# A change to a kernel

A Trainium2 kernel in raw Bass. Each change is traced through the code before it is run; then its result is given, and at the end why.

## The inputs

From the reference program:

~~~python
kernel_name = 'mk_adaln_d2_jaxref_r8_ace0a3'
~~~

The reference program's inputs, by name, type and shape:

~~~text
L0_attn_x: float32 [1, 1024, 512]
L0_attn_A_log: float32 [512, 16]
L0_attn_D: float32 [512]
L0_attn_x_proj_w: float32 [48, 512]
L0_attn_dt_proj_w: float32 [512, 16]
L0_attn_dt_proj_b: float32 [512]
L0_ffn_base_W: float32 [512, 512]
L0_ffn_base_b: float32 [512]
L0_ffn_router_W: float32 [15, 512]
L0_ffn_router_b: float32 [15]
L0_ffn_A: float32 [8, 16, 512]
L0_ffn_B: float32 [8, 512, 16]
L0_ffn_expert_map: int32 [15]
L0_c: float32 [1, 512]
L0_wmod: float32 [512, 3072]
L1_attn_w_attn: float32 [512, 1536]
L1_attn_b_attn: float32 [1536]
L1_attn_w_proj: float32 [512, 512]
L1_attn_b_proj: float32 [512]
L1_ffn_w_gate: float32 [1376, 512]
L1_ffn_w_up: float32 [1376, 512]
L1_ffn_w_down: float32 [512, 1376]
L1_c: float32 [1, 512]
L1_wmod: float32 [512, 3072]
~~~

## The kernel

This version passes the check below. Parts that the changes do not touch are left out, as marked.

~~~python
import math
from contextlib import ExitStack
import numpy as np
import concourse.bass as bass
from concourse import mybir
SQRT_HALF = 0.5 ** 0.5
P = 128
T, D = 1024, 512
NT, DC = T // P, D // P
HALF = 512
NS, RANK = 16, 16
E, R, NR = 8, 16, 15
NH, HD = 32, 16
GH = 4
NG = NH // GH
INTER = 1376
IC = (INTER + P - 1) // P
EPS = 1e-5
MAGIC = 12582912.0
LOW = -3e38
ATT_K = 96
ATT_R = 3
ATT_A = 24
ATT_S = ATT_K + ATT_A
ATT_ALL = ATT_S + ATT_R
PARTS_Q = (0, 0, 1, 1, 0, 2)
PARTS_K = (0, 1, 0, 1, 2, 0)
# ... lines 28 to 31 left out
ALU = mybir.AluOpType
ACT = mybir.ActivationFunctionType
AX = mybir.AxisListType.X
UNITS = (
# ... lines 36 to 41 left out
UNIT_COLS = (1024, 1024, 1024, 1024, 512)
UNIT_AT = (0, 1024, 2048, 3072, 4096)
NU = len(UNITS)
FU = NU * GH
SPIECES = tuple((i, k0, min(512, (i + 1) * P - k0)) for i in range(NT) for k0 in (0, 512) if k0 < (i + 1) * P)
NP1 = len(SPIECES)
NPG = NP1 * GH
S_FROM, S_STEP, R_AT = 0, 3, 17
def program(nc, a, out):
    ctx = ExitStack()
    with ctx:
        KB = 1024
        base = 16512
        def at(name, kb, shape, dt=F32, off=0):
            return nc.alloc_sbuf_tensor_at(name, shape, dt, offset=base + int(kb * KB) + off)
        x_tok = at("x_tok", 0, [P, NT, D])
# ... lines 58 to 62 left out
        def tiny(name, shape, dt=F32):
            n = int(np.prod(shape[1:])) * (2 if dt == BF16 else 4)
            t = nc.alloc_sbuf_tensor_at(name, shape, dt, offset=base + small[0])
            small[0] += (n + 31) // 32 * 32
            assert small[0] <= 30 * KB
            return t
# ... lines 69 to 88 left out
        F_AT, H_AT, WP_AT, G_AT = 32, 80, 96, 104
# ... lines 90 to 92 left out
        OT = at("OT", F_AT + 43, [P, T])
        hT = at("hT", H_AT, [P, DC, T])
        AO = at("AO", H_AT, [P, NT, D])
# ... lines 96 to 104 left out
        RG = G_AT + 72
        sp_log = at("sp_log", RG, [P, DC, HALF])
        sp_exp = at("sp_exp", RG + 8, [P, DC, HALF])
        sp_w = at("sp_w", RG + 16, [P, DC, HALF])
        dA = at("dA", RG, [P, DC, HALF])
        dBx = at("dBx", RG + 8, [P, DC, HALF])
        hs = at("hs", RG + 16, [P, 2, HALF])
        hC = at("hC", RG + 20, [P, 2, HALF])
        B_sb = at("B_sb", RG + 24, [P, 2, HALF])
        dtin = at("dtin", WP_AT, [RANK, T])
        BCs = at("BCs", WP_AT + 4, [96, T], BF16)
        zb = at("zb", WP_AT + 6, [P, HALF], BF16)
        mid = at("mid", WP_AT + 7, [2 * NS, HALF], BF16)
        lgt = at("lgt", RG, [P, NT, NR])
        prb = at("prb", RG + 1, [P, NT, NR])
# ... lines 120 to 131 left out
        hwT = at("hwT", G_AT + 44, [P, T])
        yst = at("yst", G_AT + 48, [P, 2, D])
        bbc = at("bbc", G_AT + 52, [P, D])
        qkf = at("qkf", G_AT + 40, [P, 2, HALF])
        qkp = at("qkp", G_AT + 44, [P, 3, 3, HALF], BF16)
        vbc = at("vbc", G_AT + 54, [P, D])
        V = at("V", G_AT + 68, [P, NT, D])
        prob = at("prob", G_AT, [P, 4608])
        stack = at("stack", G_AT + 20, [P, 2, 2, GH, T], BF16)
        negm = at("negm", G_AT + 52, [P, P], BF16)
        Vp = at("Vp", G_AT + 84, [P, 2, NT, GH, 32])
        mrow = at("mrow", G_AT + 92, [P, 2, GH, NT])
        rr = at("rr", G_AT + 92, [P, GH * NT], off=256)
        rd = at("rd", G_AT + 92, [GH * NT, P], off=512)
        r3 = at("r3", G_AT + 93, [GH * NT, 3, P], BF16)
        rec = at("rec", G_AT + 94, [P, 2, 4, GH])
        AOT = at("AOT", G_AT, [P, DC, T])
        bpc = at("bpc", G_AT + 66, [P, D])
        wd = at("wd", G_AT + 24, [P, IC, D])
        inter = at("inter", G_AT + 56, [P, IC, T])
        f_e = at("f_e", G_AT, [P, 2, HALF])
        f_r = at("f_r", G_AT + 4, [P, 2, HALF])
        f_y = at("f_y", G_AT + 8, [P, 2, HALF])
        f_s = at("f_s", G_AT + 12, [P, 2, HALF])
        f_m = at("f_m", G_AT + 16, [P, 2, HALF])
        f_a = at("f_a", G_AT + 20, [P, 2, HALF])
        ps = ctx.enter_context(nc.psum_tensor("ps", [P, 8, HALF], F32))
        parts_dram = nc.dram_tensor("parts_dram", (3, 2 * D, T), BF16, kind="Internal").ap()
        sems = {}
        def sem(name):
            if name not in sems:
                sems[name] = ctx.enter_context(nc.semaphore(name))
            return sems[name]
        for n in ("in_c in_x in_id in_misc in_l0 in_lf in_attn in_proj in_gu in_down in_att "
                  "c_exp c_silu mod_acc mod_mm mod_done negA setup "
                  "ln_ve ln_rstd ln_norm ln_tr ln_hT "
                  "xp_mm xp_dt xp_bc dt_mm sp_e sp_w sp_act sp_lo sp_dve sp_free "
                  "b_mm c_mm b_evac da_done dbx_done scan_done st_done hc_done sum_done y_done ym yt "
                  "x0 ar_mm r_soft r_exp hw_done hw_tr hw_evac f0_mm f0_y x1 x1pre bias0 "
                  "qk_mm qk_evac qk_split v_mm v_done "
                  "s_mm m_done rr_max r_part rec_done r_rdy rt_mm rt_evac st_mm exp_done pv_done ot_evac ot_tr ao_done vp_rdy vp_init "
                  "aot_tr aot_evac pj_mm pj_y x2 x2pre bias1 "
                  "g_mm f_exp f_sgn f_y0 f_out dn_mm dn_y0 dn_sgn dn_y dn_done out_dma dchain pchain achain").split():
            sem(n)
        in_wm = [[sem(f"in_wm{l}{k}") for k in range(DC)] for l in range(2)]
        qk_wr = [sem(f"qk_wr{i}") for i in range(3)]
        stk = [[sem(f"stk{i}{a_}") for a_ in range(2)] for i in range(2)]
        rrow = [sem(f"rrow{i}") for i in range(2)]
        S = sems
        block = ctx.enter_context(nc.Block())
        def half(h):
            return slice(h * HALF, (h + 1) * HALF)
        def tile(t):
            return slice(t * P, (t + 1) * P)
        def groups(eng, body):
            body(0, 0, False)
            body(1, 1, False)
            with eng.Fori(1, NG // 2 - 1) as m:
                body(m * 2, 0, False)
                body(m * 2 + 1, 1, False)
            body(NG - 2, 0, False)
            body(NG - 1, 1, True)
        def first(g):
            return isinstance(g, int) and g == 0
        def scan_turns(eng, body):
            for h in range(2):
                body(h, 0, h == 0, False)
                with eng.Fori(1, NS // 2 - 1) as m:
                    body(h, m, False, False)
                body(h, NS // 2 - 1, False, True)
        def M_of(i):
            return min(P, INTER - (i % IC) * P)
        def sign(act, i, M):
            act.wait_ge(S["f_y0"], i + 1)
            if i >= 2:
                act.wait_ge(S["f_out"], i - 1)
            act.activation(f_s[0:M, i % 2, :], f_y[0:M, i % 2, :], ACT.Sign, scale=-1.0).then_inc(S["f_sgn"], 1)
        @block.sync
        def _(sp):
            def load(dst, src, s):
                sp.dma_start(dst, src).then_inc(s, 16)
            load(cc[:], a["c"], S["in_c"])
            load(x_tok[:], a["x"], S["in_x"])
            load(identf[:], a["ident"], S["in_id"])
            for k in range(DC):
                load(wmod[:, k, :], a["wmod0"][k * P:(k + 1) * P, :], in_wm[0][k])
            misc = [(sel[:].bitcast(U16), a["sel"]), (nA[:], a["A_log"]), (dtb[:], a["dt_b"]), (Dp[:], a["D"]),
                    (bqk[:], a["b_qk"]), (identb[:].bitcast(U16), a["identb"])]
            for dst, src in misc:
                load(dst, src, S["in_misc"])
            load(xpw[:], a["xpw"].rearrange("(k p) n -> p k n", p=P), S["in_l0"])
            load(dtw[:], a["dtw"], S["in_l0"])
            load(wbase[:], a["wbase"].rearrange("(k p) n -> p k n", p=P), S["in_lf"])
            load(war[:], a["war"].rearrange("(k p) n -> p k n", p=P), S["in_lf"])
            load(wlb[:], a["wlb"], S["in_lf"])
            load(wattn[:], a["wattn"].rearrange("(k p) n -> p k n", p=P), S["in_attn"])
            sp.wait_ge(S["mod_mm"], 1)
            for k in range(DC):
                load(wmod[:, k, :], a["wmod1"][k * P:(k + 1) * P, :], in_wm[1][k])
            sp.wait_ge(S["x0"], NT)
            for dst, src in ((lower[:], a["lower"]), (eidx[:], a["eidx"]), (emapi[:], a["emap"].partition_broadcast(P)),
                             (rb[:], a["router_b"].partition_broadcast(P)), (bbc[:], a["base_b"].partition_broadcast(P))):
                load(dst, src, S["bias0"])
            sp.wait_ge(S["mod_mm"], 2)
            load(wg[:], a["wg"].rearrange("(k p) n -> p k n", p=P), S["in_gu"])
            load(wu[:], a["wu"].rearrange("(k p) n -> p k n", p=P), S["in_gu"])
            load(wproj[:], a["wproj"].rearrange("(k p) n -> p k n", p=P), S["in_proj"])
            sp.wait_ge(S["x1"], NT)
            load(vbc[:], a["b_v"].partition_broadcast(P), S["bias1"])
            load(bpc[:], a["b_proj"].partition_broadcast(P), S["bias1"])
            for i in range(16):
                sp.wait_ge(S["qk_split"], i + 1)
                ob, h = i // 2, i % 2
                for part in range(3):
                    sp.dma_start(parts_dram[part, ob * P:(ob + 1) * P, half(h)], qkp[:, i % 3, part, :]) \
                      .then_inc(qk_wr[i % 3], 16)
            for i in range(3):
                sp.wait_ge(qk_wr[i], 16 * 3 * len(range(i, 16, 3)))
            sp.wait_ge(S["v_done"], NT)
            sp.wait_ge(S["qk_evac"], 16)
            load(negm[:].bitcast(U16), a["negm"], S["in_att"])
            for s in range(2):
                for j in range(GH):
                    load(stack[ATT_K:ATT_S, s, 0, j, :].bitcast(U16), a["qconst"], S["in_att"])
                    load(stack[ATT_S:ATT_ALL, s, 1, j, :].bitcast(U16), a["kones"], S["in_att"])
            def load_stack(g, s, a_):
                pair = slice(2 * a_, 2 * a_ + 2)
                for o, order in ((0, PARTS_Q), (1, PARTS_K)):
                    for b, part in enumerate(order):
                        src = parts_dram[part, bass.ds(g * (GH * HD) + (o * D + a_ * 2 * HD), 2 * HD), :]
                        load(stack[16 * b:16 * b + 16, s, o, pair, :],
                             src.rearrange("(h d) t -> d h t", d=HD), stk[s][a_])
                load(stack[ATT_K:ATT_S, s, 1, pair, :].bitcast(U16),
                     a["alibi"][bass.ds(g * GH + 2 * a_, 2), :, :].rearrange("h r t -> r h t"), stk[s][a_])
            def load_shift(g, s):
                sp.wait_ge(S["rt_evac"], g + 1)
                for r in range(3):
                    load(stack[ATT_S + r:ATT_S + r + 1, s, 0, :, :]
                         .rearrange("o h (i c) -> o (h i) c", c=P), r3[:, r, :], rrow[s])
# ... lines 271 to 274 left out
            def attention(g, s, last):
                if last:
                    return
                if not (isinstance(g, int) and g == 0):
                    sp.wait_ge(S["st_mm"], g * FU)
                load_stack(g + 1, 1 - s, 1)
                if not (isinstance(g, int) and g + 2 >= NG):
                    sp.wait_ge(S["st_mm"], g * FU + FU // 2)
                    load_stack(g + 2, s, 0)
                load_shift(g + 1, 1 - s)
# ... lines 285 to 289 left out
            for t in range(NT):
                sp.wait_ge(S["dn_done"], t + 1)
                sp.dma_start(out[tile(t), :], x_tok[:, t, :]).then_inc(S["out_dma"], 16)
            sp.wait_ge(S["out_dma"], 16 * NT)
        @block.gpsimd
        def _(pool):
            n = [0]
            def link(ins):
                n[0] += 1
                ins.then_inc(S["pchain"], 1)
                pool.wait_ge(S["pchain"], n[0])
# ... lines 301 to 304 left out
            def ln_rstd(l, h):
                pool.wait_ge(S["ln_ve"], 2 * l + h + 1)
                pool.tensor_tensor(rstd[:, 4 * h:4 * h + 4], veps[:, 4 * h:4 * h + 4], mhalf[:, 0:4], ALU.pow) \
                    .then_inc(S["ln_rstd"], 1)
            def pre_add(l, s, row):
                for t in range(NT):
                    pool.wait_ge(S["ln_norm"], NT * l + t + 1)
                    pool.tensor_tensor(x_tok[:, t, :], x_tok[:, t, :], row, ALU.add).then_inc(S[s], 1)
            def add_out(sy, sx, spre):
                for t in range(NT):
                    pool.wait_ge(S[sy], t + 1)
                    pool.wait_ge(S[spre], t + 1)
                    pool.tensor_tensor(x_tok[:, t, :], x_tok[:, t, :], yst[:, t % 2, :], ALU.add) \
                        .then_inc(S[sx], 1)
            ln_rstd(0, 0)
            ln_rstd(0, 1)
            for i in range(2 * DC):
                h, c = i // DC, i % DC
                if c == 0:
                    for c_ in range(DC):
                        pool.wait_ge(S["sp_e"], DC * h + c_ + 1)
                        pool.tensor_tensor(uT[:, c_, half(h)], sp_exp[:, c_, :], uT[:, c_, half(h)], ALU.subtract) \
                            .then_inc(S["sp_lo"], 1)
                pool.wait_ge(S["sp_dve"], i + 1)
                link(pool.tensor_tensor(dtT[:, c, half(h)], dtT[:, c, half(h)], sp_log[:, c, :], ALU.add))
                pool.tensor_tensor(uT[:, c, half(h)], dtT[:, c, half(h)], hT[:, c, half(h)], ALU.mult) \
                    .then_inc(S["sp_free"], 1)
            pool.wait_ge(S["sp_free"], 2 * DC)
            def scan(h, m, first_, last):
                for o in range(2):
                    N = m * 2 + (16 * h + o)
                    pool.wait_ge(S["b_evac"], N + 1)
                    for c in range(DC):
                        if not (first_ and o == 0):
                            pool.wait_ge(S["scan_done"], N * DC + (c - 3))
                        pool.tensor_tensor(dBx[:, c, :], uT[:, c, half(h)], B_sb[:, o, :], ALU.mult) \
                            .then_inc(S["dbx_done"], 1)
# ... lines 342 to 351 left out
            pool.wait_ge(S["v_done"], NT)
            link(pool.memset(Vp[:, :, :, :, HD:32], 0.0))
            link(pool.memset(Vp[:, :, :, :, HD:HD + 1], 1.0))
            pool.wait_ge(S["in_att"], 16 * (1 + 2 * 2 * GH))
            pool.wait_ge(S["in_misc"], 16 * 6)
            def values(g, s):
                if not (isinstance(g, int) and g < 2):
                    pool.wait_ge(S["pv_done"], g * FU - FU)
                pool.tensor_copy(Vp[:, s, :, :, 0:HD],
                                 V[:, :, bass.ds(g * (GH * HD), GH * HD)]
                                 .rearrange("p t (h d) -> p t h d", d=HD)).then_inc(S["vp_rdy"], 1)
            values(0, 0)
            def attention(g, s, last):
                if last:
                    return
                values(g + 1, 1 - s)
            groups(pool, attention)
            add_out("pj_y", "x2", "x2pre")
            ln_rstd(3, 0)
            ln_rstd(3, 1)
        @block.scalar
        def _(act):
            n = [0]
            def link(ins):
                n[0] += 1
                ins.then_inc(S["achain"], 1)
                act.wait_ge(S["achain"], n[0])
            A_ = act.activation
            act.wait_ge(S["in_c"], 16)
            A_(ce[:], cc[:], ACT.Exp, scale=-1.0).then_inc(S["c_exp"], 1)
            def ln_out(l, layer, jshift, jscale):
                for h in range(2):
                    act.wait_ge(S["ln_tr"], NT * l + 4 * h + 4)
                    if h == 0:
                        act.wait_ge(S["mod_done"], layer + 1)
                    for c in range(DC):
                        A_(hT[:, c, half(h)], ps[:, 4 * h + c, :], ACT.Identity,
                           scale=modc[:, layer, jscale, c:c + 1], bias=modc[:, layer, jshift, c:c + 1]) \
                            .then_inc(S["ln_hT"], 1)
            act.wait_ge(S["in_misc"], 16 * 6)
            A_(nA[:], nA[:], ACT.Exp).then_inc(S["negA"], 1)
            ln_out(0, 0, 0, 1)
            for h in range(2):
                for c in range(DC):
                    i = DC * h + c
                    act.wait_ge(S["dt_mm"], i + 1)
                    if h:
                        act.wait_ge(S["sp_free"], c + 1)
                    link(A_(sp_log[:, c, :], ps[:, 4 * h + c, :], ACT.Abs, bias=dtb[:, c:c + 1]))
                    link(A_(sp_exp[:, c, :], sp_log[:, c, :], ACT.Exp, scale=-1.0))
                    A_(uT[:, c, half(h)], sp_exp[:, c, :], ACT.Square, scale=SQRT_HALF).then_inc(S["sp_e"], 1)
                for c in range(DC):
                    act.wait_ge(S["sp_w"], DC * h + c + 1)
                    A_(sp_log[:, c, :], sp_w[:, c, :], ACT.Ln).then_inc(S["sp_act"], 1)
            act.wait_ge(S["sp_free"], 2 * DC)
            act.wait_ge(S["negA"], 2)
            def scan(h, m, first_, last):
                for o in range(2):
                    N = m * 2 + (16 * h + o)
                    act.wait_ge(S["b_mm"], N + 1)
                    if not first_:
                        act.wait_ge(S["dbx_done"], N * DC - 4)
                    A_(B_sb[:, o, :], ps[:, 6 + o, :], ACT.Copy).then_inc(S["b_evac"], 1)
                    for c in range(DC):
                        if not (first_ and o == 0):
                            act.wait_ge(S["scan_done"], N * DC + (c - 3))
                        A_(dA[:, c, :], dtT[:, c, half(h)], ACT.Exp,
                           scale=nA[:, bass.ds(m * 2 + (o + c * NS), 1)]).then_inc(S["da_done"], 1)
            scan_turns(act, scan)
            ln_out(1, 0, 3, 4)
            act.wait_ge(S["r_soft"], 1)
            A_(prb[:], lgt[:], ACT.Exp).then_inc(S["r_exp"], 1)
            for b in range(2):
                act.wait_ge(S["hw_tr"], 4 * b + 4)
                A_(hwT[:, half(b)], ps[:, b, :], ACT.Copy).then_inc(S["hw_evac"], 1)
            ln_out(2, 1, 0, 1)
            for i in range(16):
                act.wait_ge(S["qk_mm"], i + 1)
                if i >= 2:
                    act.wait_ge(S["qk_split"], i - 1)
                A_(qkf[:, i % 2, :], ps[:, i % 4, :], ACT.Identity, bias=bqk[:, i // 2:i // 2 + 1],
                   scale=1.0 / HD if i < 8 else 1.0).then_inc(S["qk_evac"], 1)
            def attention(g, s, last):
                for f in range(FU):
                    u = f % NU
                    act.wait_ge(S["st_mm"], g * FU + (f + 1))
                    if not (first(g) and f < NU):
                        act.wait_ge(S["pv_done"], g * FU + (f - NU + 1))
                    b0 = 2 + 2 * (f % 2)
                    nb = UNIT_COLS[u] // HALF
                    A_(prob[:, UNIT_AT[u]:UNIT_AT[u] + UNIT_COLS[u]].rearrange("p (b c) -> p b c", b=nb),
                       ps[:, b0:b0 + nb, :], ACT.Exp).then_inc(S["exp_done"], 1)
                act.wait_ge(S["pv_done"], g * FU + FU)
                if not first(g):
                    act.wait_ge(S["ot_tr"], g * 2)
                for b in range(2):
                    A_(OT[:, half(b)], ps[:, 6 + b, :], ACT.Copy).then_inc(S["ot_evac"], 1)
            groups(act, attention)
            for h in range(2):
                act.wait_ge(S["aot_tr"], 4 * h + 4)
                for c in range(DC):
                    A_(AOT[:, c, half(h)], ps[:, 4 * h + c, :], ACT.Copy).then_inc(S["aot_evac"], 1)
            ln_out(3, 1, 3, 4)
            for i in range(2 * IC):
                ib, s = i % IC, i % 2
                M = min(P, INTER - ib * P)
                act.wait_ge(S["g_mm"], i + 1)
                if i >= 2:
                    act.wait_ge(S["f_y0"], i - 1)
                A_(f_e[0:M, s, :], ps[0:M, 2 * s, :], ACT.Exp, scale=-1.0).then_inc(S["f_exp"], 1)
                if i >= 1:
                    sign(act, i - 1, M_of(i - 1))
            sign(act, 2 * IC - 1, M_of(2 * IC - 1))
            for t in range(NT):
                act.wait_ge(S["dn_y0"], t + 1)
                if t >= 2:
                    act.wait_ge(S["dn_y"], t - 1)
                A_(f_s[:, t % 2, :], f_y[:, t % 2, :], ACT.Sign, scale=-1.0).then_inc(S["dn_sgn"], 1)
        @block.tensor
        def _(pe):
            mm = pe.matmul
            def ln_transpose(l, h):
                for t in range(4 * h, 4 * h + 4):
                    pe.wait_ge(S["ln_norm"], NT * l + t + 1)
                    for c in range(DC):
                        ins = pe.transpose(ps[:, 4 * h + c, (t % 4) * P:(t % 4 + 1) * P],
                                           xn[:, t % 2, c * P:(c + 1) * P], identf[:])
                    ins.then_inc(S["ln_tr"], 1)
            def modulations(layer, cols, rows, bank):
                pe.wait_ge(S["mod_acc"], layer + 1)
                for j in cols:
                    for c in range(DC):
                        mm(ps[:, bank, j * DC + c:j * DC + c + 1], wmod[:, 0, j * D + c * P:j * D + (c + 1) * P],
                           ones[:, 0:1], start=True, stop=True)
                for r, j in enumerate(rows):
                    ins = mm(ps[:, bank + 1 + r, :], ones[:], wmod[:, 0, j * D:(j + 1) * D], start=True, stop=True)
                ins.then_inc(S["mod_mm"], 1)
            pe.wait_ge(S["in_id"], 16)
            pe.wait_ge(S["setup"], 3)
            ln_transpose(0, 0)
            modulations(0, (0, 1, 2, 3, 4), (5,), 6)
            pe.wait_ge(S["mod_done"], 1)
            ln_transpose(0, 1)
            pe.wait_ge(S["in_l0"], 32)
            for h in range(2):
                pe.wait_ge(S["ln_hT"], 4 * h + 4)
                for k in range(DC):
                    ins = mm(ps[0:64, 4 * h, :], xpw[:, k, :], hT[:, k, half(h)], start=(k == 0), stop=(k == DC - 1))
                ins.then_inc(S["xp_mm"], 1)
                pe.wait_ge(S["xp_dt"], h + 1)
                for c in range(DC):
                    mm(ps[:, 4 * h + c, :], dtw[:, c * P:(c + 1) * P], dtin[:, half(h)], start=True, stop=True) \
                        .then_inc(S["dt_mm"], 1)
            def broadcast(h, n, o, guarded):
                N = n + 16 * h
                if guarded:
                    pe.wait_ge(S["b_evac"], N - 1)
                mm(ps[:, 6 + o, :], sel[:, bass.ds(n, 1)].to_broadcast([96, P]), BCs[:, half(h)],
                   start=True, stop=True).then_inc(S["b_mm"], 1)
                if guarded:
                    pe.wait_ge(S["hc_done"], N * DC - 4)
                mm(ps[:, 4 + o, :], sel[:, bass.ds(n + NS, 1)].to_broadcast([96, P]), BCs[:, half(h)],
                   start=True, stop=True).then_inc(S["c_mm"], 1)
            def scan(h, m, first_, last):
                if isinstance(m, int) and m == 0:
                    if h == 0:
                        pe.wait_ge(S["in_misc"], 16 * 6)
                        pe.wait_ge(S["xp_bc"], 2)
                        pe.wait_ge(S["sp_dve"], 2 * DC)
# ... lines 521 to 527 left out
                for o in range(2):
                    N = m * 2 + (16 * h + o)
# ... lines 530 to 548 left out
            ln_transpose(1, 1)
            pe.wait_ge(S["in_lf"], 48)
            pe.wait_ge(S["ln_hT"], 16)
            for t in range(NT):
# ... lines 553 to 556 left out
            def base_out(t):
                for k in range(DC):
                    mm(ps[:, 4 + t % 4, :], hT[:, k, tile(t)], wbase[:, k, :], start=(k == 0), stop=False)
            def lora_out(t):
                mm(ps[:, 4 + t % 4, :], hwT[:, tile(t)], wlb[:], start=False, stop=True).then_inc(S["f0_mm"], 1)
            for t in range(4):
                base_out(t)
# ... lines 564 to 578 left out
            ln_transpose(2, 1)
            pe.wait_ge(S["in_attn"], 16)
            pe.wait_ge(S["ln_hT"], 24)
            for i in range(16):
# ... lines 583 to 595 left out
            def shift_transpose(g):
                pe.wait_ge(S["r_rdy"], g + 1)
                pe.transpose(ps[0:GH * NT, 0, 0:P], rr[:], identf[:]).then_inc(S["rt_mm"], 1)
            def stack_waits(s, g, n):
                return (g - s) * (8 * n) + 16 * n
            pe.wait_ge(S["qk_evac"], 16)
            pe.wait_ge(S["v_done"], NT)
            pe.wait_ge(S["in_att"], 16 * (1 + 2 * 2 * GH))
            def scores(g, s, p):
                j, (i, k0, w) = p // NP1, SPIECES[p % NP1]
# ... lines 606 to 619 left out
            def transposed_scores(g, s, f):
# ... lines 621 to 632 left out
                ins.then_inc(S["st_mm"], 1)
            def weighted_values(g, s, f, beside=None):
                j, u = f // NU, f % NU
                if f == 0:
# ... lines 637 to 651 left out
            def attention(g, s, last):
                for f in range(FU):
# ... lines 654 to 662 left out
                    if ahead:
                        if S_STEP > 3 and len(UNITS[(f - 2) % NU]) != 2:
                            scores(g + 1, 1 - s, p + 2)
                        scores(g + 1, 1 - s, p + S_STEP - 1)
                    if not last and f == R_AT:
                        shift_transpose(g + 1)
                weighted_values(g, s, FU - 2)
                weighted_values(g, s, FU - 1)
                for b in range(2):
# ... lines 672 to 678 left out
                    for t in range(4):
                        ins = pe.transpose(ps[:, 1 - b, tile(t)], OT[:, (4 * b + t) * P:(4 * b + t + 1) * P], identf[:])
                    ins.then_inc(S["ot_tr"], 1)
            groups(pe, attention)
            pe.wait_ge(S["ao_done"], 2 * NG)
            for h in range(2):
                for t in range(4 * h, 4 * h + 4):
# ... lines 686 to 688 left out
                    ins.then_inc(S["aot_tr"], 1)
            pe.wait_ge(S["in_proj"], 16)
            for t in range(NT):
                pe.wait_ge(S["aot_evac"], 4 if t < 4 else 8)
                if t >= 4:
                    pe.wait_ge(S["pj_y"], t - 3)
                for k in range(DC):
                    ins = mm(ps[:, t % 4, :], AOT[:, k, tile(t)], wproj[:, k, :], start=(k == 0), stop=(k == DC - 1))
                ins.then_inc(S["pj_mm"], 1)
            pe.wait_ge(S["x2"], NT)
            ln_transpose(3, 0)
            ln_transpose(3, 1)
            pe.wait_ge(S["in_gu"], 32)
            for i in range(2 * IC):
                h, ib, s = i // IC, i % IC, i % 2
                M = M_of(i)
                pe.wait_ge(S["ln_hT"], 28 + 4 * h)
                if i >= 2:
                    pe.wait_ge(S["f_y0"], i - 1)
                for b, w in ((0, wg), (1, wu)):
                    for k in range(DC):
                        ins = mm(ps[0:M, 2 * s + b, :], w[:, k, ib * P:ib * P + M], hT[:, k, half(h)],
                                 start=(k == 0), stop=(k == DC - 1))
                ins.then_inc(S["g_mm"], 1)
            pe.wait_ge(S["in_down"], 32)
            for t in range(NT):
                pe.wait_ge(S["f_out"], IC * (t // 4 + 1))
                if t >= 4:
                    pe.wait_ge(S["dn_y"], t - 3)
                for k in range(IC):
                    M = M_of(k)
                    ins = mm(ps[:, 4 + t % 4, :], inter[0:M, k, tile(t)], wd[0:M, k, :],
                             start=(k == 0), stop=(k == IC - 1))
                ins.then_inc(S["dn_mm"], 1)
        @block.vector
        def _(v):
            n = [0]
            def link(ins):
                n[0] += 1
                ins.then_inc(S["dchain"], 1)
                v.wait_ge(S["dchain"], n[0])
            ts, tt, stt = v.tensor_scalar, v.tensor_tensor, v.scalar_tensor_tensor
            def ln_norm(l, h):
                for t in range(4 * h, 4 * h + 4):
                    v.bn_stats(stats[:, t, :], x_tok[:, t, :]).then_inc(S["dchain"], 1)
                    n[0] += 1
                v.wait_ge(S["dchain"], n[0])
                for t in range(4 * h, 4 * h + 4):
                    v.bn_aggr(mv[:, t, :], stats[:, t, :]).then_inc(S["dchain"], 1)
                    n[0] += 1
                v.wait_ge(S["dchain"], n[0])
                ts(veps[:, 4 * h:4 * h + 4], mv[:, 4 * h:4 * h + 4, 1], EPS, None, ALU.add).then_inc(S["ln_ve"], 1)
                v.wait_ge(S["ln_rstd"], 2 * l + h + 1)
                for t in range(4 * h, 4 * h + 4):
                    if not (l == 0 and t < 2):
                        v.wait_ge(S["ln_tr"], NT * l + t - 1)
                    ts(xn[:, t % 2, :], x_tok[:, t, :], mv[:, t, 0:1], rstd[:, t:t + 1], ALU.subtract, ALU.mult) \
                        .then_inc(S["ln_norm"], 1)
            def mod_sum(layer):
                v.wait_ge(in_wm[layer][0], 16)
                link(ts(wmod[:, 0, :], wmod[:, 0, :], sc[:, layer, 0:1], None, ALU.mult))
                for k in range(1, DC):
                    v.wait_ge(in_wm[layer][k], 16)
                    ins = stt(wmod[:, 0, :], wmod[:, k, :], sc[:, layer, k:k + 1], wmod[:, 0, :], ALU.mult, ALU.add)
                    if k < DC - 1:
                        link(ins)
                ins.then_inc(S["mod_acc"], 1)
            def gate(dst, src, tmp):
                link(ts(tmp, src, 0.0, 2.0, ALU.is_ge, ALU.mult))
                link(stt(dst, tmp, 1.0, src, ALU.subtract, ALU.mult))
                link(ts(dst, dst, 0.25, None, ALU.max))
                link(stt(dst, tmp, 1.0, dst, ALU.subtract, ALU.mult))
            v.wait_ge(S["in_c"], 16)
            v.wait_ge(S["c_exp"], 1)
            link(ts(ce[:], ce[:], 1.0, None, ALU.add))
            link(v.reciprocal(ce[:], ce[:]))
            link(tt(sc[:], cc[:], ce[:], ALU.mult))
            v.wait_ge(S["in_x"], 16)
            ln_norm(0, 0)
            mod_sum(0)
# ... lines 769 to 775 left out
            link(ts(bqk[:, 0:4], bqk[:, 0:4], 1.0 / HD, None, ALU.mult))
            ts(nA[:], nA[:], -1.0, None, ALU.mult).then_inc(S["negA"], 1)
            ts(modc[:, 0, 4, :], modc[:, 0, 4, :], 1.0, None, ALU.add).then_inc(S["mod_done"], 1)
            ln_norm(0, 1)
            v.wait_ge(S["in_misc"], 16 * 6)
            bcf = wrk[0:32, :]
            for h in range(2):
# ... lines 783 to 793 left out
                for c in range(DC):
                    v.wait_ge(S["sp_e"], DC * h + c + 1)
                    ts(sp_w[:, c, :], sp_exp[:, c, :], 1.0, None, ALU.add).then_inc(S["sp_w"], 1)
                for c in range(DC):
                    ts(dtT[:, c, half(h)], ps[:, 4 * h + c, :], dtb[:, c:c + 1], 0.0, ALU.add, ALU.max)
# ... lines 799 to 806 left out
            def scan(h, m, first_, last):
                def contribution(o, c):
                    N = m * 2 + (16 * h + o)
                    v.wait_ge(S["scan_done"], N * DC + (c + 1))
                    if h == 0:
                        v.tensor_copy(state[:, bass.ds(m * 2 + (o + c * NS), 1)], hs[:, c % 2, HALF - 1:HALF]) \
                            .then_inc(S["st_done"], 1)
                    v.wait_ge(S["c_mm"], N + 1)
                    if not (first_ and o == 0 and c < 2):
                        v.wait_ge(S["sum_done"], N * DC + (c - 1))
                    tt(hC[:, c % 2, :], hs[:, c % 2, :], ps[:, 4 + o, :], ALU.mult).then_inc(S["hc_done"], 1)
                before = None
                for o in range(2):
                    N = m * 2 + (16 * h + o)
# ... lines 821 to 832 left out
                if last:
# ... lines 834 to 838 left out
                    for t in range(4):
                        v.wait_ge(S["yt"], 4 * h + t + 1)
                        tt(x_tok[:, 4 * h + t, :], x_tok[:, 4 * h + t, :], ps[:, t, :], ALU.add).then_inc(S["x0"], 1)
                    if h == 0:
                        v.wait_ge(S["st_done"], DC * NS)
# ... lines 844 to 857 left out
            link(v.reduce_max(mx, lgt[:], AX))
            tt(lgt[:], lgt[:], mx.unsqueeze(2).to_broadcast([P, NT, NR]), ALU.subtract).then_inc(S["r_soft"], 1)
            v.wait_ge(S["r_exp"], 1)
            link(v.reduce_sum(sm, prb[:], AX))
# ... lines 862 to 892 left out
            def gated(mmsem, ysem, xsem, bank, g):
                for t in range(NT):
                    v.wait_ge(S[mmsem], t + 1)
                    if t >= 2:
                        v.wait_ge(S[xsem], t - 1)
                    tt(yst[:, t % 2, :], ps[:, bank + t % 4, :], g[:], ALU.mult).then_inc(S[ysem], 1)
# ... lines 899 to 907 left out
            link(ts(modc[:, 1, 4, :], modc[:, 1, 4, :], 1.0, 1.0 / 128.0, ALU.add, ALU.mult))
            ts(modc[:, 1, 3, :], modc[:, 1, 3, :], 1.0 / 128.0, None, ALU.mult).then_inc(S["mod_done"], 1)
            v.wait_ge(S["x1"], NT)
            ln_norm(2, 0)
# ... lines 912 to 914 left out
            for i in range(16):
# ... lines 916 to 921 left out
                link(v.tensor_copy(qkp[:, s3, 1, :], qkf[:, s, :]))
                tt(qkp[:, s3, 2, :], qkf[:, s, :], qkp[:, s3, 1, :], ALU.subtract).then_inc(S["qk_split"], 1)
            for t in range(NT):
                v.wait_ge(S["v_mm"], t + 1)
                tt(V[:, t, :], ps[:, 4 + t % 4, :], vbc[:], ALU.add).then_inc(S["v_done"], 1)
            v.wait_ge(S["v_done"], NT)
            v.wait_ge(qk_wr[0], 48 * 6)
# ... lines 929 to 931 left out
            def maxima(g, s):
# ... lines 933 to 938 left out
                if not first(g):
                    v.wait_ge(S["rt_mm"], g)
                tt(rr[:], flat_m[:, 0, :], flat_m[:, 1, :], ALU.max).then_inc(S["rr_max"], 1)
                v.wait_ge(S["rr_max"], g + 1)
                ts(rr[:], rr[:], -1.0, None, ALU.mult) \
                    .then_inc(S["r_rdy"], 1)
                v.wait_ge(S["rt_mm"], g + 1)
# ... lines 946 to 949 left out
                v.wait_ge(S["r_part"], g * 3 + 1)
                tt(rd[:], pr, r3[:, 0, :], ALU.subtract).then_inc(S["r_part"], 1)
                v.wait_ge(S["r_part"], g * 3 + 2)
                v.tensor_copy(r3[:, 1, :], rd[:]).then_inc(S["r_part"], 1)
                v.wait_ge(S["r_part"], g * 3 + 3)
                tt(r3[:, 2, :], rd[:], r3[:, 1, :], ALU.subtract).then_inc(S["rt_evac"], 1)
            maxima(0, 0)
            def attention(g, s, last):
                if not last:
                    maxima(g + 1, 1 - s)
                for b in range(2):
                    v.wait_ge(S["ot_tr"], g * 2 + (b + 1))
                    o = ps[:, 1 - b, :].rearrange("p (t j d) -> p t j d", t=4, d=32)
                    v.reciprocal(rec[:, b, :, :], o[:, :, :, HD]).then_inc(S["rec_done"], 1)
                    v.wait_ge(S["rec_done"], g * 2 + (b + 1))
                    tt(AO[:, 4 * b:4 * b + 4, bass.ds(g * (GH * HD), GH * HD)].rearrange("p t (j d) -> p t j d", d=HD),
                       o[:, :, :, 0:HD], rec[:, b, :, :].unsqueeze(3).to_broadcast([P, 4, GH, HD]), ALU.mult) \
                        .then_inc(S["ao_done"], 1)
            groups(v, attention)
            gated("pj_mm", "pj_y", "x2", 0, ga1)
            v.wait_ge(S["x2"], NT)
            ln_norm(3, 0)
            ln_norm(3, 1)
            def trunc(y, s, M, sgn_sem, sgn_count, dst, dst_scale=None):
                link(ts(f_a[0:M, s, :].bitcast(I32), y.bitcast(I32), 0x7FFFFFFF, None, ALU.bitwise_and))
                link(ts(f_m[0:M, s, :], f_a[0:M, s, :], MAGIC, None, ALU.add))
                link(stt(f_a[0:M, s, :], f_m[0:M, s, :], MAGIC, f_a[0:M, s, :], ALU.subtract, ALU.subtract))
                link(stt(f_m[0:M, s, :], f_a[0:M, s, :], 0.0, f_m[0:M, s, :], ALU.is_gt, ALU.subtract))
                v.wait_ge(sgn_sem, sgn_count)
                return stt(dst, f_m[0:M, s, :], MAGIC, f_s[0:M, s, :], ALU.add, ALU.mult)
            for i in range(2 * IC):
                h, ib, s = i // IC, i % IC, i % 2
                M = M_of(i)
                v.wait_ge(S["f_exp"], i + 1)
                link(ts(f_r[0:M, s, :], f_e[0:M, s, :], 1.0, None, ALU.add))
                link(v.reciprocal(f_r[0:M, s, :], f_r[0:M, s, :]))
                link(stt(f_r[0:M, s, :], ps[0:M, 2 * s, :], 128.0, f_r[0:M, s, :], ALU.mult, ALU.mult))
                if i >= 2:
                    v.wait_ge(S["f_sgn"], i - 1)
                link(tt(f_y[0:M, s, :], f_r[0:M, s, :], ps[0:M, 2 * s + 1, :], ALU.mult))
                ts(f_y[0:M, s, :], f_y[0:M, s, :], -128.0, 127.0, ALU.max, ALU.min).then_inc(S["f_y0"], 1)
                v.wait_ge(S["f_y0"], i + 1)
                trunc(f_y[0:M, s, :], s, M, S["f_sgn"], i + 1, inter[0:M, ib, half(h)]).then_inc(S["f_out"], 1)
            for t in range(NT):
                s = t % 2
                v.wait_ge(S["dn_mm"], t + 1)
                link(ts(f_y[:, s, :], ps[:, 4 + t % 4, :], 128.0, -128.0, ALU.mult, ALU.max))
                ts(f_y[:, s, :], f_y[:, s, :], 127.0, None, ALU.min).then_inc(S["dn_y0"], 1)
                v.wait_ge(S["dn_y0"], t + 1)
                link(trunc(f_y[:, s, :], s, P, S["dn_sgn"], t + 1, f_r[:, s, :]))
                tt(f_r[:, s, :], f_r[:, s, :], gb1[:], ALU.mult).then_inc(S["dn_y"], 1)
                v.wait_ge(S["dn_y"], t + 1)
                tt(x_tok[:, t, :], x_tok[:, t, :], f_r[:, s, :], ALU.add).then_inc(S["dn_done"], 1)
def bf16_bits(x):
    b = np.ascontiguousarray(x, dtype=np.float32).view(np.uint32)
    return ((b + 0x7FFF + ((b >> 16) & 1)) >> 16).astype(np.uint16)
def bf16_value(b):
    return (b.astype(np.uint32) << 16).view(np.float32)
def alibi_slopes():
    cp2 = 2 ** math.floor(math.log2(NH))
    b = 2 ** (-2 ** (-(math.log2(cp2) - 3)))
    return (b ** np.arange(1, cp2 + 1, dtype=np.float32)).astype(np.float32)
def constants():
    def three(x):
        h = bf16_bits(x)
        m = bf16_bits(x - bf16_value(h))
        return h, m, bf16_bits(x - bf16_value(h) - bf16_value(m))
    sl = alibi_slopes()
    p = np.arange(P)
    j = np.arange(T)
    qconst = np.zeros((ATT_A, T), np.float32)
    alibi = np.zeros((NH, ATT_A, T), np.uint16)
    for b in range(NT):
        qconst[3 * b:3 * b + 3, b * P:(b + 1) * P] = 1.0
        for n, part in enumerate(three(sl[:, None] * (j - (b * P + 64)).astype(np.float32)[None, :])):
            alibi[:, 3 * b + n, :] = part
    return {
        "ident": np.eye(P, dtype=np.float32), "identb": bf16_bits(np.eye(P)),
        "sel": bf16_bits(np.tile(np.eye(2 * NS), (3, 1))),
        "negm": bf16_bits(np.where(p[:, None] > p[None, :], -1e38, 0.0)),
        "qconst": bf16_bits(qconst), "kones": bf16_bits(np.ones((ATT_R, T))), "alibi": alibi,
        "lower": np.tile(np.tril(np.ones((NR, NR), np.float32), -1)[None], (P, 1, 1)),
        "eidx": np.tile(np.arange(E, dtype=np.float32)[None, :, None], (P, 1, NR)),
    }
def kernel(**inp):
# ... lines 1035 to 1044 left out
    arrays = dict(
# ... lines 1046 to 1049 left out
        D=cols(g["L0_attn_D"]), dt_b=cols(g["L0_attn_dt_proj_b"]),
# ... lines 1051 to 1061 left out
    aps = {k: nc.dram_tensor(f"in_{k}", x.shape, mybir.dt.from_np(x.dtype), kind="ExternalInput").ap()
           for k, x in arrays.items()}
    out = nc.dram_tensor("out_x", (T, D), F32, kind="ExternalOutput").ap()
# ... lines 1065 to 1068 left out
~~~

## The check

Each version is built for the chip and then run in the instruction-level simulator with its race detector on. The run must end, and the outputs must be finite and agree with the reference within bounds. A version can fail by a data race, a semaphore race, a deadlock, NaN or inf, wrong values, a read of memory that it has not written, or a refusal by the build. The simulator fills memory that was never written with NaN and refuses most reads of bytes that still belong to an earlier tile.

## Change 1, to the kernel above

~~~diff
--- before.py
+++ after.py
@@ -147,14 +147,15 @@
         rec = at("rec", G_AT + 94, [P, 2, 4, GH])
         AOT = at("AOT", G_AT, [P, DC, T])
         bpc = at("bpc", G_AT + 66, [P, D])
-        wd = at("wd", G_AT + 24, [P, IC, D])
-        inter = at("inter", G_AT + 56, [P, IC, T])
         f_e = at("f_e", G_AT, [P, 2, HALF])
         f_r = at("f_r", G_AT + 4, [P, 2, HALF])
         f_y = at("f_y", G_AT + 8, [P, 2, HALF])
         f_s = at("f_s", G_AT + 12, [P, 2, HALF])
-        f_m = at("f_m", G_AT + 16, [P, 2, HALF])
-        f_a = at("f_a", G_AT + 20, [P, 2, HALF])
+        f_a = at("f_a", G_AT + 16, [P, 2, HALF])
+        f_m = at("f_m", G_AT + 20, [P, 2, HALF])
+        wd = at("wd", G_AT + 24, [P, IC, D])
+        inter = at("inter", G_AT + 46, [P, IC, T], BF16)
+        wdp = at("wdp", G_AT + 68, [P, 3, IC, D], BF16)
         ps = ctx.enter_context(nc.psum_tensor("ps", [P, 8, HALF], F32))
         parts_dram = nc.dram_tensor("parts_dram", (3, 2 * D, T), BF16, kind="Internal").ap()
         sems = {}
@@ -162,7 +163,7 @@
             if name not in sems:
                 sems[name] = ctx.enter_context(nc.semaphore(name))
             return sems[name]
-        for n in ("in_c in_x in_id in_misc in_l0 in_lf in_attn in_proj in_gu in_down in_att "
+        for n in ("in_c in_x in_id in_misc in_l0 in_lf in_attn in_proj in_gu in_down wd_p0 wd_p1 wd_p2 wd_r0 wd_r1 in_att "
                   "c_exp c_silu mod_acc mod_mm mod_done negA setup "
                   "ln_ve ln_rstd ln_norm ln_tr ln_hT "
                   "xp_mm xp_dt xp_bc dt_mm sp_e sp_w sp_act sp_lo sp_dve sp_free "
@@ -201,11 +202,6 @@
                 body(h, NS // 2 - 1, False, True)
         def M_of(i):
             return min(P, INTER - (i % IC) * P)
-        def sign(act, i, M):
-            act.wait_ge(S["f_y0"], i + 1)
-            if i >= 2:
-                act.wait_ge(S["f_out"], i - 1)
-            act.activation(f_s[0:M, i % 2, :], f_y[0:M, i % 2, :], ACT.Sign, scale=-1.0).then_inc(S["f_sgn"], 1)
         @block.sync
         def _(sp):
             def load(dst, src, s):
@@ -367,6 +363,13 @@
                 values(g + 1, 1 - s)
             groups(pool, attention)
             add_out("pj_y", "x2", "x2pre")
+            for i in range(IC + 1):
+                for part, k in ((0, i), (1, i - 1)):
+                    if 0 <= k < IC:
+                        M = M_of(k)
+                        pool.wait_ge(S[f"wd_p{part}"], k + 1)
+                        pool.tensor_tensor(wd[0:M, k, :], wd[0:M, k, :], wdp[0:M, part, k, :], ALU.subtract) \
+                            .then_inc(S[f"wd_r{part}"], 1)
             ln_rstd(3, 0)
             ln_rstd(3, 1)
         @block.scalar
@@ -455,18 +458,29 @@
             for i in range(2 * IC):
                 ib, s = i % IC, i % 2
                 M = min(P, INTER - ib * P)
+                for part in range(3):
+                    k = i - part
+                    if 0 <= k < IC:
+                        if part == 0 and k == 0:
+                            act.wait_ge(S["in_down"], 32)
+                        if part:
+                            act.wait_ge(S[f"wd_r{part - 1}"], k + 1)
+                        A_(wdp[0:M_of(k), part, k, :], wd[0:M_of(k), k, :], ACT.Copy).then_inc(S[f"wd_p{part}"], 1)
                 act.wait_ge(S["g_mm"], i + 1)
                 if i >= 2:
                     act.wait_ge(S["f_y0"], i - 1)
-                A_(f_e[0:M, s, :], ps[0:M, 2 * s, :], ACT.Exp, scale=-1.0).then_inc(S["f_exp"], 1)
-                if i >= 1:
-                    sign(act, i - 1, M_of(i - 1))
-            sign(act, 2 * IC - 1, M_of(2 * IC - 1))
+                link(A_(f_e[0:M, s, :], ps[0:M, 2 * s, :], ACT.Exp, scale=-1.0))
+                link(A_(f_e[0:M, s, :], f_e[0:M, s, :], ACT.Ln, bias=1.0))
+                A_(f_e[0:M, s, :], f_e[0:M, s, :], ACT.Exp, scale=-1.0).then_inc(S["f_exp"], 1)
+                act.wait_ge(S["f_y0"], i + 1)
+                if i >= 2:
+                    act.wait_ge(S["f_out"], i - 1)
+                A_(f_s[0:M, s, :], f_y[0:M, s, :], ACT.Sign).then_inc(S["f_sgn"], 1)
             for t in range(NT):
                 act.wait_ge(S["dn_y0"], t + 1)
                 if t >= 2:
                     act.wait_ge(S["dn_y"], t - 1)
-                A_(f_s[:, t % 2, :], f_y[:, t % 2, :], ACT.Sign, scale=-1.0).then_inc(S["dn_sgn"], 1)
+                A_(f_s[:, t % 2, :], f_y[:, t % 2, :], ACT.Sign).then_inc(S["dn_sgn"], 1)
         @block.tensor
         def _(pe):
             mm = pe.matmul
@@ -710,15 +724,16 @@
                         ins = mm(ps[0:M, 2 * s + b, :], w[:, k, ib * P:ib * P + M], hT[:, k, half(h)],
                                  start=(k == 0), stop=(k == DC - 1))
                 ins.then_inc(S["g_mm"], 1)
-            pe.wait_ge(S["in_down"], 32)
+            pe.wait_ge(S["wd_p2"], IC)
             for t in range(NT):
                 pe.wait_ge(S["f_out"], IC * (t // 4 + 1))
                 if t >= 4:
                     pe.wait_ge(S["dn_y"], t - 3)
                 for k in range(IC):
                     M = M_of(k)
-                    ins = mm(ps[:, 4 + t % 4, :], inter[0:M, k, tile(t)], wd[0:M, k, :],
-                             start=(k == 0), stop=(k == IC - 1))
+                    for part in range(3):
+                        ins = mm(ps[:, 4 + t % 4, :], inter[0:M, k, tile(t)], wdp[0:M, part, k, :],
+                                 start=(k == 0 and part == 0), stop=(k == IC - 1 and part == 2))
                 ins.then_inc(S["dn_mm"], 1)
         @block.vector
         def _(v):
@@ -970,7 +985,7 @@
             v.wait_ge(S["x2"], NT)
             ln_norm(3, 0)
             ln_norm(3, 1)
-            def trunc(y, s, M, sgn_sem, sgn_count, dst, dst_scale=None):
+            def trunc(y, s, M, sgn_sem, sgn_count, dst):
                 link(ts(f_a[0:M, s, :].bitcast(I32), y.bitcast(I32), 0x7FFFFFFF, None, ALU.bitwise_and))
                 link(ts(f_m[0:M, s, :], f_a[0:M, s, :], MAGIC, None, ALU.add))
                 link(stt(f_a[0:M, s, :], f_m[0:M, s, :], MAGIC, f_a[0:M, s, :], ALU.subtract, ALU.subtract))
@@ -981,9 +996,7 @@
                 h, ib, s = i // IC, i % IC, i % 2
                 M = M_of(i)
                 v.wait_ge(S["f_exp"], i + 1)
-                link(ts(f_r[0:M, s, :], f_e[0:M, s, :], 1.0, None, ALU.add))
-                link(v.reciprocal(f_r[0:M, s, :], f_r[0:M, s, :]))
-                link(stt(f_r[0:M, s, :], ps[0:M, 2 * s, :], 128.0, f_r[0:M, s, :], ALU.mult, ALU.mult))
+                link(stt(f_r[0:M, s, :], ps[0:M, 2 * s, :], 128.0, f_e[0:M, s, :], ALU.mult, ALU.mult))
                 if i >= 2:
                     v.wait_ge(S["f_sgn"], i - 1)
                 link(tt(f_y[0:M, s, :], f_r[0:M, s, :], ps[0:M, 2 * s + 1, :], ALU.mult))
@@ -993,13 +1006,13 @@
             for t in range(NT):
                 s = t % 2
                 v.wait_ge(S["dn_mm"], t + 1)
-                link(ts(f_y[:, s, :], ps[:, 4 + t % 4, :], 128.0, -128.0, ALU.mult, ALU.max))
+                link(ts(f_y[:, s, :], ps[:, 4 + t % 4, :], -128.0, -128.0, ALU.mult, ALU.max))
                 ts(f_y[:, s, :], f_y[:, s, :], 127.0, None, ALU.min).then_inc(S["dn_y0"], 1)
                 v.wait_ge(S["dn_y0"], t + 1)
                 link(trunc(f_y[:, s, :], s, P, S["dn_sgn"], t + 1, f_r[:, s, :]))
                 tt(f_r[:, s, :], f_r[:, s, :], gb1[:], ALU.mult).then_inc(S["dn_y"], 1)
                 v.wait_ge(S["dn_y"], t + 1)
-                tt(x_tok[:, t, :], x_tok[:, t, :], f_r[:, s, :], ALU.add).then_inc(S["dn_done"], 1)
+                tt(x_tok[:, t, :], x_tok[:, t, :], f_r[:, s, :], ALU.subtract).then_inc(S["dn_done"], 1)
 def bf16_bits(x):
     b = np.ascontiguousarray(x, dtype=np.float32).view(np.uint32)
     return ((b + 0x7FFF + ((b >> 16) & 1)) >> 16).astype(np.uint16)
~~~

### Trace

1. Hunks in order.
   - Layout: `f_a`/`f_m` swap places, `inter` becomes BF16 at G+46, and `wdp` (3 BF16 parts) is new at G+68.
   - Semaphores `wd_p0..2` and `wd_r0`, `wd_r1` are added.
   - The helper `sign` is removed.
   - Pool gets a loop over `wd`/`wdp` between `add_out` and `ln_rstd(3, 0)`.
   - ACT's FFN loop gets the `wdp` copies, a sigmoid made of Exp, Ln, Exp in `f_e`, and an inline Sign without the negative scale; the down loop's Sign changes alike.
   - PE's down loop waits on `wd_p2` and runs three matmuls per k.
   - DVE drops the add and reciprocal and reads `f_e`; the down scale becomes -128, and the final add becomes a subtract.

2. Space.
   - `wd` is 11·512·4 = 22528 B, so G+24..46. `inter` is 11·1024·2 = 22528 B, so G+46..68. `wdp` is 3·11·512·2 = 33792 B, so G+68..101.
   - The top is 16512 + (104+101)·1024 = 226432 B, against 224 KiB = 229376 B; 2944 B remain. It fits.

3. Does the new `inter` or `wdp` cover live data?
   - `inter` covers `yst` (48..52), `bbc`, `vbc`, `bpc` (66..68), `negm` and the tail of `stack`, among others. DVE writes `inter` only after `v.wait_ge(S["x2"], NT)`, and each `x2` comes from Pool's add that read `yst`, after `x2pre`. That add also follows `pj_mm`, which PE issued after its attention matmuls; the skill's tensor engine page states that matmuls complete in program order.
   - `wdp` covers `V`, `Vp`, `mrow`, `rr`, `rd`, `r3`, `rec`, among others. ACT writes it after `ln_out(3, 1, 3, 4)`, which depends on `x2` through `ln_norm` and `ln_tr`. The last `rec` read carries `ao_done`, on which PE waits before the AO transposes. The printed consumers are closed.
   - `f_a`/`f_m` merely trade G+16 and G+20, and are used by DVE alone.

4. Do the signs still agree?
   - In `trunc`, f_m ends as gt - (r + MAGIC), so (f_m + MAGIC)·f_s = -(r - gt)·f_s. With f_s = sign(y), `inter` holds -trunc(y).
   - The down product is negated, and `-128.0` with max -128 and min 127 restores it. The second `trunc` negates again, and `ALU.subtract` into `x_tok` undoes that. Signs agree.
   - Integers from -128 to 127 are exact in bf16.
   - exp(-ln(1 + e^-g)) is the sigmoid.

5. ACT's loop against DVE.
   - At i = 0 the Exp/Ln/Exp increments `f_exp` to 1. DVE makes `f_y0` 1, and ACT's Sign makes `f_sgn` 1. `trunc` waits for that, giving `f_out` 1.
   - At i = 2 ACT waits for `f_y0` ≥ 1 before reusing `f_e` slot 0, and for `f_out` ≥ 1 before `f_s`.
   - At i = 21 the waits are 20, 22 and 20, all reachable. The removed `sign` waits, `f_y0` i+1 and `f_out` i-1, both reappear inline. The in-place steps are chained by `link`.

6. The split loops taken alone.
   - ACT at i = 0 does p0(0). At i = 1 it does p0(1), then waits `wd_r0` ≥ 1 and does p1(0). At i = 2 it does p0(2), waits `wd_r0` ≥ 2 for p1(1), then waits `wd_r1` ≥ 1 for p2(0). At i = 12 it does p2(10).
   - Pool at i = 0 does r0(0) after `wd_p0` ≥ 1. At i = 1 it does r0(1) after `wd_p0` ≥ 2, then r1(0) after `wd_p1` ≥ 1. At i = 11 it does r1(10) only.
   - Between the two loops there is no cycle. M is 96 for k = 10 on both sides, and on PE.
   - PE waits `wd_p2` ≥ 11, which ACT reaches at i = 12. `in_down` is waited for by ACT at i = 0; Pool's access follows through `wd_p0`. The loading lines for `wd` are partly left out and its place is unchanged.

7. What lies after the Pool loop on the same queue? The printed order is:
   `add_out("pj_y", "x2", "x2pre")`, the split loop, `ln_rstd(3, 0)`, `ln_rstd(3, 1)`.
   The first Pool instruction in the loop sits behind `pool.wait_ge(S["wd_p0"], 1)`. Can ACT give that increment while Pool stands there?
   - The only increment of `wd_p0` is `.then_inc(S[f"wd_p{part}"], 1)` in ACT's FFN loop, which comes after `ln_out(3, 1, 3, 4)`.
   - `ln_out(3, ...)` at h = 0 waits `ln_tr` ≥ 8·3 + 4 + 0 = 28.
   - `ln_tr` values 25 to 28 come from PE's `ln_transpose(3, 0)`, whose first wait is `ln_norm` ≥ 25.
   - `ln_norm` 25 comes from DVE's `ln_norm(3, 0)`, behind `v.wait_ge(S["ln_rstd"], 2 * l + h + 1)` = 7.
   - `ln_rstd` gains one per Pool call. The seventh is `ln_rstd(3, 0)`, queued behind the wait for `wd_p0`.

   The ring is Pool to ACT to PE to DVE to Pool.

8. Could another line supply one of these?
   - The Pool lines left out (342 to 351 and near 301) must hold `ln_rstd` for layers 1 and 2, making six in total with the two printed for layer 0.
   - A call for layer 3 there would itself need `ln_ve` ≥ 7, which DVE raises only after `x2`, so it could not have run earlier.
   - `wd_p0` is a new name, and every hunk that uses it is printed. No other engine increments it. Pool waits are in program order on its queue, so nothing behind can pass.
   - Before the change, `ln_rstd(3, 0)` followed `add_out` directly, so this ring did not exist.

9. Remaining places.
   - The matmul start flag is set at k = 0, part 0, and stop at k = 10, part 2: one group per bank 4 + t % 4, so accumulation is sound. Both operands are bf16.
   - Pool's mixed fp32 and bf16 subtract runs in SBUF only, so PSUM is not involved. The skill does not say whether the dtype mix is limited on Pool; DVE's `tt(rd[:], pr, r3[:, 0, :], ...)` mixes likewise.
   - `bias=1.0` for Ln is an immediate, which the skill's ScalarE page allows; the builder's handling of it is not printed.

10. Weighing. Memory overlap, signs, counts and the inner handshakes close. The placement of Pool's split loop before `ln_rstd(3, 0)` closes a ring that exists on every schedule: Pool at `wd_p0` ≥ 1, ACT at `ln_tr` ≥ 28, PE at `ln_norm` ≥ 25, DVE at `ln_rstd` ≥ 7. Nothing after the proj stage would run, so value faults would not be reached. The forecast is a deadlock.

Verdict before the run: it deadlocks (chance of passing: 3 in 100).

### Result

The version deadlocked.

~~~text
DeadlockException: Deadlock detected!
simulate(): machine quiescent with 52 timeline(s) still parked — deadlock:
  core 0 I-1005: parked on SemWait { wait: SyncWait { sync_type: semaphore, id: 110, ant_name: Some("wd_p0"), wait_mode: sem_ge_imm, wait_value: Some(1), wait_reg: None }, receive_overhead_ns: 35 }
  core 0 I-1989: parked on SemWait { wait: SyncWait { sync_type: semaphore, id: 126, ant_name: Some("ln_tr"), wait_mode: sem_ge_imm, wait_value: Some(28), wait_reg: None }, receive_overhead_ns: 4 }
  core 0 I-5321: parked on SemWait { wait: SyncWait { sync_type: semaphore, id: 125, ant_name: Some("ln_norm"), wait_mode: sem_ge_imm, wait_value: Some(25), wait_reg: None }, receive_overhead_ns: 29 }
[cut]
~~~

## Trying a fix

Step 7 found this fault: `wd_p0` ≥ 1 is Pool's park, `ln_tr` ≥ 28 ACT's and `ln_norm` ≥ 25 PE's; DVE's is past the cut. A repair must queue both `ln_rstd(3, ...)` calls before Pool's split loop, keeping both streams whole.

~~~diff
--- before.py
+++ after.py
@@ -364,4 +364,6 @@
             groups(pool, attention)
             add_out("pj_y", "x2", "x2pre")
+            ln_rstd(3, 0)
+            ln_rstd(3, 1)
             for i in range(IC + 1):
                 for part, k in ((0, i), (1, i - 1)):
@@ -371,6 +373,4 @@
                         pool.tensor_tensor(wd[0:M, k, :], wd[0:M, k, :], wdp[0:M, part, k, :], ALU.subtract) \
                             .then_inc(S[f"wd_r{part}"], 1)
-            ln_rstd(3, 0)
-            ln_rstd(3, 1)
         @block.scalar
         def _(act):
~~~

Both `ln_rstd(3, ...)` calls need only `ln_ve` 7 and 8, which DVE raises after `x2`, so ACT can reach `wd_p0` and the ring is open. No count or address changes. The left-out loading lines of `wd`, now needed at ACT's first step, and the values of the Exp, Ln, Exp sigmoid before truncation were hidden until now. Steps 3 to 6 hold, so a pass is likely. Chance of passing: 86 in 100.

The patched version passed the check.

The run confirms the new order and the rest of the change for the check; the patched version was not run on a chip. The patch cures the fault and gives up nothing: ACT first raises `wd_p0` after `ln_out(3, 1, 3, 4)`, whose h = 1 half waits `ln_tr` ≥ 32 and so already needs both `ln_rstd` calls. The same move serves both calls, and the printed lines show no other place to mend. The "must" of the try holds only while ACT's first copies into `wdp` stay behind `ln_out(3, 1, 3, 4)`.

## Why change 1 failed

The rule comes from the code: a wait blocks what follows it in its engine's program, so a producer may not stand behind a wait that depends on it. In the kernel before the change, `ln_rstd(3, 0)` directly followed `add_out`, with no wait on ACT's FFN loop between them. The Trainium skill's page on PSUM calls the GpSimd queue strict FIFO, so a chip should hang too (not run).

The trace in hindsight. The forecast was right, and step 7 decided it.

Step 10 is false in "Nothing after the proj stage would run": DVE's `ln_norm(3, 0)` issues four `bn_stats`, four `bn_aggr` and the `veps` op before its wait on `ln_rstd`.

Step 8 inferred the four `ln_rstd` calls of layers 1 and 2 from lines left out; of those six, only the two for layer 0 are printed. Steps 3 and 6 also leaned on unseen lines. Step 6 is false in calling the loading lines of `wd` partly left out: none of them is printed.

The patched version keeps the bf16 `wdp` parts, the mixed-type Pool subtract, `bias=1.0` and the layout, so step 9's doubts and the memory checks are settled for the check, not for the chip. No second fault showed.

To carry over. When a wait on another engine is inserted in an engine's program, alone or in a loop, check each instruction queued after it: if the awaited increment needs one of them, directly or through other engines, the program deadlocks.
